# A change to a kernel

A Trainium2 kernel in raw Bass. Each change is traced through the code before it is run; then its result is given, and at the end why.

## The inputs

From the reference program:

~~~python
kernel_name = 'mk_adaln_d2_jaxref_r8_0af8b9'
~~~

The reference program's inputs, by name, type and shape:

~~~text
L0_attn_x: float32 [4, 1024, 128]
L0_attn_qkv_w: float32 [128, 384]
L0_attn_qkv_b: float32 [384]
L0_attn_out_w: float32 [128, 128]
L0_attn_out_b: float32 [128]
L0_attn_proj: float32 [16, 8, 64]
L0_ffn_Wr: float32 [128, 64]
L0_ffn_br: float32 [64]
L0_ffn_Wup: float32 [64, 128, 32]
L0_ffn_bup: float32 [64, 32]
L0_ffn_Wgate: float32 [64, 128, 32]
L0_ffn_bgate: float32 [64, 32]
L0_ffn_Wdown: float32 [64, 32, 128]
L0_ffn_bdown: float32 [64, 128]
L0_c: float32 [4, 128]
L0_wmod: float32 [128, 768]
L1_attn_W_qkv: float32 [384, 128]
L1_attn_W_out: float32 [128, 128]
L1_attn_b_out: float32 [128]
L1_ffn_w_gate: float32 [352, 128]
L1_ffn_w_up: float32 [352, 128]
L1_ffn_w_down: float32 [128, 352]
L1_c: float32 [4, 128]
L1_wmod: float32 [128, 768]
~~~

## The kernel

This version passes the check below. Parts that the changes do not touch are left out, as marked.

~~~python
from contextlib import ExitStack
import concourse.bass as bass
from concourse import mybir
F32 = mybir.dt.float32
F16 = mybir.dt.float16
BF16 = mybir.dt.bfloat16
U32 = mybir.dt.uint32
ALU = mybir.AluOpType
ACT = mybir.ActivationFunctionType
AX = mybir.AxisListType
ds = bass.ds
P = 128
NB = 4
L = 1024
T = NB * L
ST = 512
# ... lines 17 to 19 left out
E, HH = 64, 32
GS, NG = 64, T // 64
BUDGET = NG * 16
EBLK = E * HH // P
# ... lines 24 to 26 left out
I_FF = 352
NBLK = [128, 128, 96]
QW = 6 * P + I_FF
class Chain:
    def __init__(self, eng, sem, turn=None, per=0, first=0):
        self.eng, self.sem, self.turn, self.per, self.n, self.first = eng, sem, turn, per, 0, first
    def __call__(self, ins):
        self.n += 1
        ins.then_inc(self.sem, 1)
        base = 0 if self.turn is None else self.turn * self.per
        self.eng.wait_ge(self.sem, base + self.first + self.n)
# ... lines 38 to 54 left out
    return nc.vector.scalar_tensor_tensor(blocks(w["xn"][:, 0:n]), blocks(src), 1.0 - 2.0 ** -24,
                                          by_block(w["rc"][:, 0:n // 16]), ALU.mult, ALU.mult)
# ... lines 57 to 61 left out
    xn, m = w["xn"][:, 0:n], w["m"][:, 0:n]
# ... lines 63 to 67 left out
    xn = w["xn"][:, 0:n]
    step(nc.vector.tensor_tensor(xn, xn, w["m"][:, 0:n], ALU.subtract))
    return nc.vector.tensor_tensor(blocks(dst), blocks(xn), by_block(w["sc"][:, 0:n // 16]), ALU.mult)
SCALE_STEPS = 1
def fp4_quant(nc, step, src, dst, n, w):
    step(fp4_normalise(nc, step, src, n, w))
    step(fp4_grid(nc, step, n, w))
# ... lines 75 to 81 stand in the diff
    with ctx:
        def sb(name, shape, dt=F32):
            return ctx.enter_context(nc.sbuf_tensor(name, shape, dt))
        def scoped(stage):
            taken = []
# ... lines 87 to 97 left out
            def sem(name):
                taken.append(stage.enter_context(nc.semaphore(name)))
                return taken[-1]
            stage.callback(clear)
            return sem, stand
        banks = ctx.enter_context(nc.psum_tensor("bank", [P, 8, ST], F32))
        bank = [banks[:, i, :] for i in range(8)]
        XT = sb("XT", [P, T])
        Hhi, Hlo = sb("Hhi", [P, T], F16), sb("Hlo", [P, T], F16)
# ... lines 107 to 123 left out
        RS = sb("RS", [P, T // 2])
        keys = sb("keys", [P, T // 2])
        F2f = sb("F2", [P, T // 2])
# ... lines 127 to 129 left out
        Wd = sb("Wd", [P, EBLK, P])
        bu, bg = sb("bu", [P, EBLK]), sb("bg", [P, EBLK])
        bd = [sb(f"bd{j}", [P, P], F16) for j in "hl"]
        spread = sb("spread", [P, EBLK, P], F16)
# ... lines 134 to 138 left out
        with ExitStack() as tmp:
            sem, stand = scoped(tmp)
            def tb(name, shape, dt=F32):
                return tmp.enter_context(nc.sbuf_tensor("prep_" + name, shape, dt))
            NU = T // ST
# ... lines 144 to 149 left out
            sq = [tb(f"sq{i}", [P, ST]) for i in range(2)]
            rs, hf = ([tb(f"{n}{i}", [P, ST]) for i in range(4)] for n in ("rs", "hf"))
            xn = [tb(f"xn{i}", [P, ST]) for i in range(NU)]
            psT, psMod, cen, var = bank[0:2], bank[2], bank[3:6], bank[6:8]
            names = ("zero", "const", "mods", "load", "wo", "cw", "ce", "silu", "mod", "dve", "w", "xt", "xtd", "cen", "sq",
                     "var", "ln", "rs", "xn", "h", "hi", "lo")
            s_ = {n: sem("prep_" + n) for n in names}
            s_x = [sem(f"prep_x{i}") for i in range(NU)]
            n_load = {"mods": 0, "load": 0, "wo": 0}
            N_FIRST, N_CONST = 3, 15
            def upto(eng, name, n):
                if n > 0:
                    eng.wait_ge(s_[name], FIRST + n)
            def cols(u):
                return slice(u * ST, (u + 1) * ST)
            stand(dma=[s_[n] for n in n_load] + s_x)
            with nc.allow_non_contiguous_dma("small transposed weights"), nc.Block() as block:
                @block.sync
                def _(sp):
                    def load(which, dst, src):
                        sp.dma_start(dst, src).then_inc(s_[which], 16)
# ... lines 171 to 181 left out
                    upto(sp, "zero", 1)
# ... lines 183 to 185 left out
                    sp.wait_ge(s_["wo"], 16 + n_load["wo"])
                @block.gpsimd
                def _(pool):
# ... lines 189 to 209 left out
                    for part in range(2):
                        v = spread[E * part:E * part + E, :, :].rearrange("p k (a c) -> p k a c", c=HH)
                        step(nc.gpsimd.affine_select(out=v, in_=v, compare_op=ALU.is_equal, fill=0.0, base=0,
                                                     pattern=[[-4, EBLK], [-1, 4], [0, HH]], channel_multiplier=1))
                    assert step.n == N_CONST
                @block.scalar
                def _(act):
                    def square(u):
                        upto(act, "cen", u + 1)
                        upto(act, "var", u - 1)
                        nc.scalar.activation(sq[u % 2][:], cen[u % 3], ACT.Square).then_inc(s_["sq"], 1)
                    def inverse_root(u):
# ... lines 222 to 224 left out
                        nc.scalar.activation(rs[u % 4][:], var[u % 2], ACT.Ln, bias=eps_ln[:]).then_inc(s_["ln"], 1)
                        upto(act, "ln", u + 1)
                        nc.scalar.activation(rs[u % 4][:], rs[u % 4][:], ACT.Exp, scale=-0.5).then_inc(s_["rs"], 1)
# ... lines 228 to 249 left out
                def _(pe):
# ... lines 251 to 262 left out
                    def variance(u):
                        upto(pe, "sq", u + 1)
                        upto(pe, "ln", u - 1)
                        nc.tensor.matmul(var[u % 2], mean_w[:], sq[u % 2][:], start=True, stop=True).then_inc(s_["var"], 1)
# ... lines 267 to 285 left out
                def _(dve):
# ... lines 287 to 290 left out
                    def normalise(u):
                        upto(dve, "rs", u + 1)
                        nc.vector.tensor_tensor(xn[u][:], cen[u % 3], rs[u % 4][:], ALU.mult).then_inc(s_["xn"], 1)
# ... lines 294 to 341 left out
        SORTED_RUN = L // 2
        SORT_LOCAL = []
        size = 2
        while size <= SORTED_RUN:
            m = size // 2
            SORT_LOCAL.append((size, m > 1))
            while m > 1:
                SORT_LOCAL.append((m, False))
                m //= 2
            size *= 2
        MERGE = [(2 * SORTED_RUN >> i, i == 0) for i in range((2 * SORTED_RUN).bit_length() - 1)]
# ... lines 353 to 362 left out
        def sort_local(dve, a, stepped, base, pads, scores_in, first, last):
            held = HELD if a == 2 else None
            own = slice(a * SORTED_RUN, (a + 1) * SORTED_RUN)
            for i in range(first, last):
# ... lines 367 to 370 left out
                src = RS[:, own] if i == 0 else keys[:, own] if i == held else pads[(i + 1) % 2][:]
                dst = keys[:, own] if i + 1 in (len(SORT_LOCAL), held) else pads[i % 2][:]
                compare_exchange(dst, src, *SORT_LOCAL[i]).then_inc(stepped, 1)
        class Router:
            def __init__(self, tag, tmp, sem):
                def tb(name, shape):
                    return tmp.enter_context(nc.sbuf_tensor(f"{tag}_{name}", shape, F32))
                self.sq, self.xn, self.rs = (tb(n, [P, ST]) for n in ("sq", "xn", "rs"))
                self.hf = self.sq
                self.pr = tb("pr", [P, 4, E])
                self.mx, self.sm, self.rc = (tb(n, [P, 4]) for n in ("mx", "sm", "rc"))
                self.s = {n: sem(f"{tag}_{n}") for n in (
                    "cen", "sq", "xc", "var", "ln", "rs", "xn", "h", "hi", "lo", "r", "lg", "ex", "pr", "t", "td",
# ... lines 384 to 391 left out
            def variance(self, pe, ps, u):
                pe.wait_ge(*self.done(u, "sq"))
                nc.tensor.matmul(ps, mean_w[:], self.sq[:], start=True, stop=True).then_inc(self.s["var"], 1)
            def logits(self, pe, ps, s, u):
                pe.wait_ge(*self.done(u, "lo"))
                for k in range(4):
                    tk = slice(s * ST + k * P, s * ST + k * P + P)
# ... lines 399 to 406 left out
            def square(self, act, ps, u):
# ... lines 408 to 410 left out
                nc.scalar.activation(self.sq[:], ps, ACT.Square).then_inc(self.s["sq"], 1)
            def inverse_root(self, act, ps, u):
# ... lines 413 to 415 left out
                nc.scalar.activation(self.rs[:], ps, ACT.Ln, bias=eps_ln[:]).then_inc(self.s["ln"], 1)
                act.wait_ge(*self.done(u, "ln"))
                nc.scalar.activation(self.rs[:], self.rs[:], ACT.Exp, scale=-0.5).then_inc(self.s["rs"], 1)
# ... lines 419 to 426 left out
            def take_centred(self, dve, ps, u):
                if u > 0:
                    dve.wait_ge(*self.done(u - 1, "hi"))
                dve.wait_ge(*self.done(u, "sq"))
                nc.vector.tensor_copy(self.xn[:], ps).then_inc(self.s["xc"], 1)
            def normalise(self, dve, s, u):
                b = s // 2
                dve.wait_ge(*self.done(u, "xc"))
                dve.wait_ge(*self.done(u, "rs"))
                nc.vector.tensor_tensor(self.xn[:], self.xn[:], self.rs[:], ALU.mult).then_inc(self.s["xn"], 1)
# ... lines 437 to 439 left out
            def h_low(self, dve, s, u):
                own = slice(s * ST, (s + 1) * ST)
                dve.wait_ge(*self.done(u, "hi"))
                dve.wait_ge(*self.done(u, "h"))
                nc.vector.tensor_tensor(Hlo[:, own], self.hf[:], Hhi[:, own], ALU.subtract).then_inc(self.s["lo"], 1)
# ... lines 445 to 467 left out
        def causal_attention():
            NCH, NU = T // P, T // ST
            with ExitStack() as tmp:
                sem, stand = scoped(tmp)
                def tb(name, shape):
                    return tmp.enter_context(nc.sbuf_tensor("att_" + name, shape, F32))
# ... lines 474 to 484 left out
                pads = [sorting[:, i * SORTED_RUN:(i + 1) * SORTED_RUN] for i in range(2)]
# ... lines 486 to 496 left out
                s_ = {n: sem("att_" + n) for n in names}
                s_load = {n: sem("att_load_" + n) for n in ("w1", "wq", "ew", "wg", "wr")}
                n_load = dict.fromkeys(s_load, 16)
                rt = Router("att_rt", tmp, sem)
# ... lines 501 to 513 left out
                with nc.allow_non_contiguous_dma("small transposed weights"), nc.Block() as block:
                    @block.sync
                    def _(sp):
                        def load(which, dst, src):
                            sp.dma_start(dst, src).then_inc(s_load[which], 16)
# ... lines 519 to 523 left out
                        sp.wait_ge(s_["wzero"], FIRST + 1)
# ... lines 525 to 535 left out
                        for n in s_load:
                            sp.wait_ge(s_load[n], n_load[n])
# ... lines 538 to 551 left out
                    def _(pe):
                        def project(s):
                            cols = slice(s * ST, (s + 1) * ST)
                            for i in range(4):
                                tk = slice(s * ST + i * P, s * ST + i * P + P)
# ... lines 557 to 562 left out
                        def tokens(t):
                            return slice(t % 4 * P, t % 4 * P + P)
                        def features(t):
# ... lines 566 to 568 left out
                            for i in range(4):
                                for r in range(4):
                                    rows, p = slice(32 * r, 32 * r + 32), 2 * r + i % 2
# ... lines 572 to 576 left out
                        def keys_by_token(t):
                            s = t // 4
                            pe.wait_ge(*feats_out(t + 1))
                            for r in range(4):
                                rows = slice(32 * r, 32 * r + 32)
# ... lines 582 to 588 left out
                        def scores(t, g):
# ... lines 590 to 595 left out
                            for i in range(4):
                                r = 2 * g + i // 2
                                for half in range(2):
                                    rows = slice(64 * half, 64 * half + 64)
# ... lines 600 to 662 left out
                        def chunk(t):
# ... lines 664 to 666 left out
                            if ph == 2 and s > 0:
                                pe.wait_ge(*rt.done(s - 1, "xc"))
                            if ph == 3 and s + 1 < NU:
                                pe.wait_ge(s_["qke"], FIRST + 2 * s + 4)
                            if ph == 0 and s > 1:
                                pe.wait_ge(*rt.done(s - 2, "td"))
# ... lines 673 to 677 left out
                            if ph == 2 and s > 0:
                                pe.wait_ge(*rt.done(s - 1, "ln"))
                            if ph == 3:
                                if s + 1 < NU:
                                    pe.wait_ge(s_["vd"], FIRST + s + 2)
                                if s > 0:
                                    pe.wait_ge(*rt.logits_taken(s - 1))
# ... lines 685 to 702 left out
                            if ph == 1 and s > 0:
                                pe.wait_ge(s_["xu"], FIRST + s)
                                rt.centre(pe, psX[0], s - 1, s - 1)
# ... lines 706 to 709 left out
                            if ph == 3 and s > 0:
                                rt.scores_back(pe, psX[0], s - 1)
                            if t + 1 < NCH:
                                keys_by_token(t + 1)
                            if ph == 1 and s > 0:
                                pe.wait_ge(s_["cd"], FIRST + t)
                                rt.variance(pe, psM, s - 1)
                            if ph == 0 and s > 0:
                                out_proj(s - 1)
                            if ph == 2 and s > 0:
# ... lines 720 to 723 left out
                                rt.logits(pe, psM, s - 1, s - 1)
# ... lines 725 to 734 left out
                    def _(act):
# ... lines 736 to 773 left out
                        def chunk(t):
# ... lines 775 to 778 left out
                            if ph == 3 and s > 0:
                                rt.exponent(act, s - 1)
                            for r in range(4):
                                if t + 1 < NCH:
                                    features(t + 1, r)
                                if ph == 2 and s > 0 and r == 1:
                                    rt.h_high(act, s - 1, s - 1)
# ... lines 786 to 788 left out
                            if ph == 1 and s > 0:
                                rt.square(act, psX[0], s - 1)
# ... lines 791 to 794 left out
                            if ph == 1 and s > 0:
                                rt.inverse_root(act, psM, s - 1)
# ... lines 797 to 809 left out
                    def _(dve):
# ... lines 811 to 847 left out
                        def add_x(s):
                            cols = slice(s * ST, (s + 1) * ST)
                            dve.wait_ge(s_["yd"], FIRST + s + 1)
                            nc.vector.tensor_tensor(XT[:, cols], XT[:, cols], yt[:], ALU.add).then_inc(s_["xu"], 1)
                        def sort(t, part):
                            if t in SORTS:
                                a, first, n = SORTS[t]
                                cut = [n * i // 4 for i in range(5)]
                                sort_local(dve, a, s_[f"sort{a}"], FIRST, pads, (rt.done(2 * a + 1, "td"),),
                                           first + cut[part], first + cut[part + 1])
                            if t in MERGES:
                                first, n = MERGES[t]
                                pair = (keys[:, 0:2 * SORTED_RUN], mg[:])
                                for i in range(first + n * part // 4, first + n * (part + 1) // 4):
                                    if i == 0:
                                        for a in range(2):
                                            dve.wait_ge(s_[f"sort{a}"], FIRST + len(SORT_LOCAL))
                                    dve.wait_ge(s_["mg"], FIRST + i)
                                    compare_exchange(pair[(i + 1) % 2], pair[i % 2], *MERGE[i]).then_inc(s_["mg"], 1)
                        prepare = Chain(dve, s_["w1"], first=FIRST)
                        def weights(t):
# ... lines 869 to 891 left out
                            if t in (10, 11):
                                half = slice((t - 10) * E * HH // 2, (t - 9) * E * HH // 2)
# ... lines 894 to 901 left out
                        def chunk(t):
# ... lines 903 to 909 left out
                            if ph == 2 and s > 0:
                                rt.normalise(dve, s - 1, s - 1)
                            if ph == 3 and s > 0:
                                rt.divide_by_sum(dve, s - 1)
# ... lines 914 to 918 left out
                            if ph == 2 and s > 0:
                                rt.h_low(dve, s - 1, s - 1)
                            sort(t, 3)
                            if ph == 1 and s > 0:
                                rt.take_centred(dve, psX[0], s - 1)
                            if ph == 2:
# ... lines 925 to 928 left out
                                if s > 0:
                                    rt.less_maximum(dve, psM, s - 1)
                            if ph == 3 and s > 0:
                                rt.take_scores(dve, psX[0], s - 1, s - 1)
                            weights(t)
                        values(0)
                        for t in range(NCH):
                            chunk(t)
                        divide(NCH - 1)
# ... lines 938 to 947 stand in the diff
            s_W, s_hh, s_dn = ([sem(f"ex_{n}{j}") for j in range(4)] for n in ("W", "hh", "dn"))
            s_pg = [[sem(f"ex_pg{i}{part}") for part in "ab"] for i in range(2)]
            s_pp = sem("ex_pp")
            s_D, s_dd, s_rec, s_y, s_x = (sem("ex_" + n) for n in ("D", "dd", "rec", "y", "x"))
            s_cen, s_sq, s_var, s_ln, s_rs, s_xn, s_h, s_hi, s_lo = (
                sem("ex_" + n) for n in ("cen", "sq", "var", "ln", "rs", "xn", "h", "hi", "lo"))
            def upto(eng, s, n):
                if not isinstance(n, int) or n > 0:
                    eng.wait_ge(s, FIRST + n)
            def tiles(eng, tile):
                tile(0, 0, 0, None)
                route_done(eng, 1)
                with eng.Fori(0, NB - 1) as r:
                    tile(r * 2 + 1, 1, r, r)
                    tile(r * 2 + 2, 0, r + 1, r)
                tile(NT - 1, 1, NB - 1, NB - 1)
# ... lines 964 to 970 stand in the diff
                        sp.wait_ge(s_hh[i], FIRST + t * 4 + j + 1)
                route_done(sp, load)
                with sp.Fori(0, NT - 1) as t:
                    for j in range(NJ):
                        for part in range(2):
                            buffer_used(t, j, part)
                            load(t + (j + 2) // NJ, (j + 2) % NJ, part)
                for j in range(NJ - 2):
                    for part in range(2):
                        buffer_used(NT - 1, j, part)
                        load(NT - 1, j + 2, part)
# ... lines 982 to 990 stand in the diff
                    upto(pe, s_xn, t)
                    nc.tensor.matmul(psC[:, :], centre_w[:], XT[:, ds(t * ST, ST)], start=True,
                                     stop=True).then_inc(s_cen, 1)
                def variance(t):
                    upto(pe, s_sq, t + 1)
                    nc.tensor.matmul(psV[:, :], mean_w[:], sq[:], start=True, stop=True).then_inc(s_var, 1)
                def tile(t, j, b, before):
                    cols = ds(t * ST, ST)
                    if before is None:
                        route_done(pe, 0)
                    for k in range(EBLK + AHEAD):
                        if k < EBLK:
                            upto(pe, s_hh[k % 4], t * 4 + k // 4)
                            nc.tensor.matmul(psW[k % 4][:, :], spread[:, k, :], F2[:, cols], start=True,
# ... lines 1005 to 1014 left out
                        if k >= AHEAD:
                            n = k - AHEAD
                            upto(pe, s_hh[n % 4], t * 4 + n // 4 + 1)
                            nc.tensor.matmul(psY[j][:, :], Wd[:, n, :], hh[n % 4][:], start=False,
                                             stop=n == EBLK - 1).then_inc(s_dn[n % 4], 1)
# ... lines 1020 to 1027 left out
            def on_act(act):
                def normal(t, b):
                    upto(act, s_cen, t + 1)
                    nc.scalar.activation(sq[:], psC[:, :], ACT.Square).then_inc(s_sq, 1)
                    upto(act, s_var, t + 1)
                    nc.scalar.activation(rs[:], psV[:, :], ACT.Ln, bias=eps_ln[:]).then_inc(s_ln, 1)
                    upto(act, s_ln, t + 1)
                    nc.scalar.activation(rs[:], rs[:], ACT.Exp, scale=-0.5).then_inc(s_rs, 1)
                    upto(act, s_xn, t + 1)
                    act.nop(nofuse=True)
                    nc.scalar.activation(Hhi[:, ds(t * ST, ST)], xn[:], ACT.Identity,
                                         bias=mod[:, 1, 0, ds(b, 1)],
                                         scale=mod[:, 1, 1, ds(b, 1)]).then_inc(s_hi, 1)
# ... lines 1041 to 1046 left out
            def on_dve(dve):
                def normalise(t, b):
                    upto(dve, s_rs, t + 1)
                    upto(dve, s_hi, t)
                    nc.vector.tensor_tensor(xn[:], psC[:, :], rs[:], ALU.mult).then_inc(s_xn, 1)
                    upto(dve, s_xn, t + 1)
                    upto(dve, s_lo, t)
                    nc.vector.tensor_scalar(hf[:], xn[:], mod[:, 1, 1, ds(b, 1)], mod[:, 1, 0, ds(b, 1)],
                                            ALU.mult, ALU.add).then_inc(s_h, 1)
                def h_low(t):
                    own = ds(t * ST, ST)
                    upto(dve, s_hi, t + 1)
                    upto(dve, s_h, t + 1)
                    nc.vector.tensor_tensor(Hlo[:, own], hf[:], Hhi[:, own], ALU.subtract).then_inc(s_lo, 1)
                def tile(t, j, b, before):
                    cols = ds(t * ST, ST)
                    for k in range(EBLK):
# ... lines 1064 to 1074 stand in the diff
                            nc.vector.tensor_scalar(rec[0][:], psD[:, :], FS * 1e-6, WS, ALU.add,
                                                    ALU.mult).then_inc(s_dd, 1)
                        if k in (2, 4, 6, 8):
                            part = slice((k // 2 - 1) * P, k // 2 * P)
                            upto(dve, s_dd, t + 1)
                            nc.vector.reciprocal(rec[1][:, part], rec[0][:, part]).then_inc(s_rec, 1)
                        if before is not None and k == 13:
                            normalise(t - 1, before)
                        if before is not None and k == EBLK - 1:
# ... lines 1084 to 1086 left out
                    nc.vector.tensor_tensor(y[:], psY[j][:, :], rec[1][:], ALU.mult).then_inc(s_y, 1)
                    upto(dve, s_y, t + 1)
                    nc.vector.scalar_tensor_tensor(XT[:, cols], y[:], mod[:, 0, 5, ds(b, 1)],
                                                   XT[:, cols], ALU.mult, ALU.add).then_inc(s_x, 1)
                tiles(dve, tile)
                normalise(NT - 1, NB - 1)
                h_low(NT - 1)
            return on_sp, on_pe, on_act, on_dve, on_pool, s_pg[0] + s_pg[1]
        def route():
# ... lines 1096 to 1110 stand in the diff
                def tb(name, shape, dt=F32):
                    return tmp.enter_context(nc.sbuf_tensor("so_" + name, shape, dt))
                other = tb("other", [P, W])
                gmin = tb("gmin", [P, 32])
                kk, th = tb("kk", [P, 16]), tb("th", [P, 16])
# ... lines 1116 to 1127 left out
                ends, nd = tb("ends", [P, 16], F16), tb("nd", [P, 16])
                below = tb("below", [P, P], F16)
                same_half = tb("same_half", [P, P], F16)
                first_half = tb("first_half", [P, P], F16)
                same_e = tb("same_e", [P, P], F16)
# ... lines 1133 to 1144 stand in the diff
                s_eq, s_pe, s_sel, s_ne = (sem("so_" + n) for n in ("eq", "pe", "sel", "ne"))
                s_fl, s_fd, s_vh, s_vo, s_cg, s_cgt, s_ends, s_ofs, s_f = (
                    sem("so_" + n) for n in ("fl", "fd", "vh", "vo", "cg", "cgt", "ends", "ofs", "f"))
                N_MASKS = 22
                last, LAST = NB - 1, T // ST - 1
                rt = Router("so_rt", tmp, sem)
                pads = [tb(f"pad{i}", [P, SORTED_RUN]) for i in range(2)]
                s_sort, s_held = sem("so_sort"), sem("so_held")
                def gate_taken(eng, m):
                    if m >= BY_DVE or m >= 0 and put_off(m):
                        eng.wait_ge(s_g, FIRST + copies(m + 1))
                    elif m >= 0:
                        eng.wait_ge(s_made, FIRST + kept(m + 1))
                s_f2 = [sem(f"so_f2{i}") for i in range(2)]
                def f2_cols(act, half, part):
                    cols = slice(half * W // 2, (half + 1) * W // 2)
                    src, s = ((fhi, s_f), (flo, s_fl))[part]
                    act.wait_ge(s, FIRST + half + 1)
                    for h in range(2):
                        dst = F2[E * part:E * part + E, half * T // 2:(half + 1) * T // 2].rearrange(
                            "p (c a t) -> p c a t", a=2, t=P)
                        act.dma_start(dst[:, :, h, :], src[E * h:E * h + E, cols].rearrange(
                            "p (c t) -> p c t", t=P)).then_inc(s_f2[half], 16)
                def route_done(eng, what):
# ... lines 1169 to 1176 stand in the diff
                        what(0, 1, 1)
                    elif eng is nc.tensor:
                        if what == 0:
                            eng.wait_ge(s_u, FIRST + ITEMS)
                            eng.wait_ge(s_g, FIRST + copies(ITEMS))
                        eng.wait_ge(s_f2[what], FIRST + 64)
# ... lines 1183 to 1189 stand in the diff
                    @block.gpsimd
                    def _(pool):
                        step = Chain(pool, s_pc, first=FIRST)
                        for m in (below, same_half, first_half, same_e, swap, zero32):
                            step(nc.gpsimd.memset(m[:], 0.0))
                        step(nc.gpsimd.iota(kk[:], pattern=[[1, 16]], base=0, channel_multiplier=0,
                                            allow_small_or_imprecise_dtypes=True))
                        a, z = slice(0, E), slice(E, P)
# ... lines 1198 to 1212 left out
                        for m in range(BY_DVE, ITEMS):
                            if put_off(m):
                                continue
                            i = kept(m)
                            pool.wait_ge(s_g, FIRST + copies(m + 1))
                            pool.wait_ge(s_store[i % NM], 16 + 16 * (i // NM))
                            nc.gpsimd.tensor_tensor(made[i % NM][:], u[i % NU_][:], g[(i - kept(BY_DVE)) % NGT][:],
# ... lines 1220 to 1222 left out
                    def _(act):
                        rt.square(act, bank[0], 0)
                        rt.inverse_root(act, bank[7], 0)
                        rt.h_high(act, LAST, 0)
                        rt.exponent(act, 0)
                        for m in range(ITEMS):
                            k, n = m % EBLK, m - BY_DVE
# ... lines 1230 to 1237 stand in the diff
                                    act.wait_ge(s_made, FIRST + i - NU_ + 1)
                                to_u, to_g = u[i % NU_], g[(i - kept(BY_DVE)) % NGT]
                            nc.scalar.activation(to_u, psU[m % 3][:, :], ACT.Silu, bias=bu[:, k:k + 1],
                                                 scale=1.0 / WS).then_inc(s_u, 1)
                            if n >= 0 or put_off(m):
                                act.wait_ge(s_G, FIRST + m + 1)
                                act.wait_ge(s_u, FIRST + m + 1)
                                if not put_off(m) and kept(m) - kept(BY_DVE) >= NGT:
# ... lines 1246 to 1252 stand in the diff
                        for i in range(2):
                            cols = slice(i * W // 2, (i + 1) * W // 2)
                            act.wait_ge(s_fd, FIRST + i + 1)
                            nc.scalar.activation(fhi[:, cols], other[:, cols], ACT.Identity, scale=FS).then_inc(s_f, 1)
                            f2_cols(act, i, 0)
# ... lines 1258 to 1260 left out
                    @block.sync
                    def _(sp):
                        def store(first, last):
                            for m in range(first, last):
                                tile = hidden[:, m // EBLK, :, :]
# ... lines 1266 to 1272 stand in the diff
                                    sp.dma_start(tile[:, slot(m), :], made[i % NM][:]).then_inc(s_store[i % NM], 16)
                        store(0, AT_SWAP)
                        sp.wait_ge(s_top, FIRST + 1)
                        sp.dma_start(other[0:E, :], key[1][E:P, :]).then_inc(s_sw, 16)
                        sp.dma_start(other[E:P, :], key[1][0:E, :]).then_inc(s_sw, 16)
                        store(AT_SWAP, ITEMS)
                        ex_sp(sp)
                    @block.tensor
                    def _(pe):
                        rt.centre(pe, bank[0], LAST, 0)
                        rt.variance(pe, bank[7], 0)
                        def up_and_gate(first, last):
                            for m in range(first, last):
                                tile, k = m // EBLK, m % EBLK
                                cols, w = slice(tile * ST, tile * ST + ST), slice(k * P, k * P + P)
# ... lines 1288 to 1295 left out
                        rt.logits(pe, bank[7], LAST, 0)
                        rt.scores_back(pe, bank[0], 0)
                        at = BY_DVE + AHEAD
                        up_and_gate(2, at)
                        pe.wait_ge(s_pc, FIRST + N_MASKS)
                        pe.wait_ge(*rt.done(0, "td"))
                        for r in range(ROUNDS):
# ... lines 1303 to 1305 left out
                            n = (r + 1) * IN_ROUNDS // ROUNDS - r * IN_ROUNDS // ROUNDS
# ... lines 1307 to 1322 left out
                        up_and_gate(at + 9, ITEMS)
                        ex_pe(pe)
                    @block.vector
                    def _(dve):
                        def rest(first, last):
                            sort_local(dve, 2, s_held, FIRST - HELD, pads, (), first, last)
                        n = HELD
                        for part, between in (
                                (lambda: rt.take_centred(dve, bank[0], 0), 4), (lambda: rt.normalise(dve, LAST, 0), 5),
                                (lambda: rt.h_low(dve, LAST, 0), 2), (lambda: rt.less_maximum(dve, bank[7], 0), 5),
                                (lambda: rt.divide_by_sum(dve, 0), 2), (lambda: rt.take_scores(dve, bank[0], LAST, 0), 2)):
                            rest(n, n + between)
                            n += between
                            part()
                        assert n == len(SORT_LOCAL)
                        made_n = 0
                        def products(n):
                            nonlocal made_n
                            for m in range(made_n, made_n + n):
                                if put_off(m):
                                    continue
                                k, i = m % EBLK, kept(m)
                                dve.wait_ge(s_G, FIRST + m + 1)
                                dve.wait_ge(s_u, FIRST + m + 1)
                                dve.wait_ge(s_store[i % NM], 16 + 16 * (i // NM))
                                nc.vector.scalar_tensor_tensor(made[i % NM][:], psG[m % 3][:, :], bg[:, k:k + 1],
                                                               u[i % NU_][:], ALU.add, ALU.mult).then_inc(s_made, 1)
                            made_n += n
                        step = Chain(dve, s_dve, first=FIRST)
                        for r, shift in enumerate(SHIFTS):
                            dve.wait_ge(s_pc, FIRST + N_MASKS)
# ... lines 1354 to 1360 stand in the diff
                        def exchange(size, flip, cols=slice(0, W)):
                            nonlocal cur, at
                            at = 1 - at
                            step(compare_exchange(key[at][:, cols], cur[:, cols], size, flip))
# ... lines 1365 to 1377 stand in the diff
                        dve.wait_ge(s_sw, FIRST + 32)
                        nc.vector.tensor_tensor(key[0][0:E, :], key[1][0:E, :], other[0:E, ::-1], ALU.max)
                        step(nc.vector.tensor_tensor(key[0][E:P, :], key[1][E:P, :], other[E:P, ::-1], ALU.min))
                        cur, at = key[0], 0
                        m = W
# ... lines 1383 to 1435 left out
                        for half in range(2):
                            cols, chunks = slice(half * W // 2, (half + 1) * W // 2), slice(8 * half, 8 * half + 8)
# ... lines 1438 to 1441 left out
                        for half in range(2):
                            cols = slice(half * W // 2, (half + 1) * W // 2)
# ... lines 1444 to 1448 left out
        def linear_attention(H32):
            EPS = 1e-6
            NT, CH = T // ST, ST // P
            with ExitStack() as tmp:
                sem, stand = scoped(tmp)
                def tb(name, shape):
                    return tmp.enter_context(nc.sbuf_tensor("la_" + name, shape, F32))
                qT = tb("qT", [P, T])
# ... lines 1457 to 1461 left out
                sq, rs, xn = (tb(n, [P, ST]) for n in ("sq", "rs", "xn"))
                names = ("one", "kv", "k", "v", "acc", "q", "qd", "kvd", "kT", "kTd", "M", "Md", "nd", "dn", "rd", "at",
                         "t", "ot", "x", "cen", "sq", "var", "ln", "rs", "xn", "h")
                s_ = {n: sem("la_" + n) for n in names}
                psKV, psQ, psA, psN, psS, psT, psC = bank[0:2], bank[2], bank[3], bank[4], bank[5], bank[6], bank[7]
                def upto(eng, name, n):
                    if n > 0:
                        eng.wait_ge(s_[name], FIRST + n)
# ... lines 1470 to 1473 left out
                with nc.Block() as block:
# ... lines 1475 to 1479 left out
                    def _(pe):
                        def keys_values(g):
                            upto(pe, "k", g - 1)
                            for i in range(2):
                                tk = slice((2 * g + i) * P, (2 * g + i + 1) * P)
# ... lines 1485 to 1496 left out
                        def queries(t):
                            upto(pe, "ln", max(0, t - t % 2 - 3 + t % 2))
                            upto(pe, "qd", t)
                            cols = slice(t * ST, (t + 1) * ST)
# ... lines 1501 to 1509 left out
                        def products(t):
                            b = t // 2
                            upto(pe, "Md", b + 1)
                            upto(pe, "qd", t + 1)
                            upto(pe, "at", t)
                            for c in range(CH):
                                q_c = qT[:, t * ST + c * P:t * ST + (c + 1) * P]
                                nc.tensor.matmul(psN[:, c * P:(c + 1) * P], q_c, kvo[b % 2][:, 0:P], start=True, stop=True)
                                m = nc.tensor.matmul(psS[:, c:c + 1], q_c, kvo[b % 2][:, P:P + 1], start=True, stop=True)
                            m.then_inc(s_["nd"], 1)
# ... lines 1520 to 1530 left out
                        def variance(t):
                            upto(pe, "sq", t + 1)
                            upto(pe, "ln", t)
                            upto(pe, "qd", min(NT, t + 4 - t % 2) if t % 2 == 0 else min(NT, t + 4))
                            nc.tensor.matmul(psQ, mean_w[:], sq[:], start=True, stop=True).then_inc(s_["var"], 1)
                        def turn(b, p, pp):
# ... lines 1537 to 1549 left out
                            if p is not None:
                                products(2 * p)
# ... lines 1552 to 1556 left out
                            if p is not None:
                                products(2 * p + 1)
# ... lines 1559 to 1573 left out
                    def _(act):
# ... lines 1575 to 1588 left out
                        def square(t):
                            upto(act, "cen", t + 1)
                            upto(act, "var", t)
                            nc.scalar.activation(sq[:], psC, ACT.Square).then_inc(s_["sq"], 1)
                        def inverse_root(t):
                            upto(act, "var", t + 1)
                            upto(act, "xn", t)
                            nc.scalar.activation(rs[:], psQ, ACT.Ln, bias=eps_ln[:]).then_inc(s_["ln"], 1)
                            upto(act, "ln", t + 1)
                            nc.scalar.activation(rs[:], rs[:], ACT.Exp, scale=-0.5).then_inc(s_["rs"], 1)
# ... lines 1599 to 1631 left out
                    def _(dve):
# ... lines 1633 to 1663 left out
                        def add_x(t):
                            own = slice(t * ST, (t + 1) * ST)
                            upto(dve, "ot", t + 1)
                            nc.vector.tensor_tensor(XT[:, own], XT[:, own], ot[t % 2][:], ALU.add).then_inc(s_["x"], 1)
                        def normalise(t):
                            upto(dve, "rs", t + 1)
                            upto(dve, "h", t)
                            nc.vector.tensor_tensor(xn[:], psC, rs[:], ALU.mult).then_inc(s_["xn"], 1)
# ... lines 1672 to 1697 left out
        def fp4_network():
            CH = ST // P
            NT = T // ST
            with ExitStack() as tmp:
                sem, stand = scoped(tmp)
                def tb(name, shape, dt=F32):
                    return tmp.enter_context(nc.sbuf_tensor("ff_" + name, shape, dt))
                hs, xq, xqT = tb("hs", [P, ST]), tb("xq", [P, ST]), tb("xqT", [P, ST])
                sg = [tb(f"sg{i}", [P, I_FF]) for i in range(2)]
                hh, hq = tb("hh", [P, CH * I_FF]), tb("hq", [P, CH * I_FF])
# ... lines 1708 to 1718 left out
                s_hs, s_T1, s_xq, s_T2, s_e2, s_GU, s_sg, s_m, s_T3, s_e3, s_hq, s_Y, s_xo, s_T4, s_e4, s_out, s_dve = (
                    sem("ff_" + n) for n in ("hs", "T1", "xq", "T2", "e2", "GU", "sg", "m", "T3", "e3", "hq", "Y", "xo",
                                             "T4", "e4", "out", "dve"))
                s_xn, s_hn, s_round, s_grid = (sem("ff_" + n) for n in ("xn", "hn", "round", "grid"))
                def upto(eng, s, n):
                    if not isinstance(n, int) or n > 0:
                        eng.wait_ge(s, FIRST + n)
# ... lines 1726 to 1730 left out
                with nc.Block() as block:
# ... lines 1732 to 1854 left out
                    def _(dve):
# ... lines 1856 to 1876 left out
                        def quantise_hidden(t):
                            upto(dve, s_hq, t)
                            fp4_divide(nc, hh[:], CH * I_FF, work_h[t % 2]).then_inc(s_hn, 1)
# ... lines 1880 to 1922 left out
                            nc.gpsimd.tensor_tensor(w["xn"][:], w["xn"][:], w["m"][:], ALU.subtract).then_inc(s_grid, 1)
                            pool.wait_ge(s_grid, FIRST + t + 1)
                            upto(pool, s_T3, t * 3)
                            nc.gpsimd.tensor_tensor(blocks(hq[:]), blocks(w["xn"][:]), by_block(w["sc"][:]),
                                                    ALU.mult).then_inc(s_hq, 1)
                    @block.sync
                    def _(sp):
                        for t in range(NT):
                            sp.wait_ge(s_e4, FIRST + t + 1)
                            sp.dma_start(out_t[t * CH:(t + 1) * CH].rearrange("c p d -> p c d"), ot[:]).then_inc(s_out, 16)
                        sp.wait_ge(s_out, 16 + NT * 16)
# ... lines 1934 to 1960 left out
~~~

## The check

Each version is built for the chip and then run in the instruction-level simulator with its race detector on. The run must end, and the outputs must be finite and agree with the reference within bounds. A version can fail by a data race, a semaphore race, a deadlock, NaN or inf, wrong values, a read of memory that it has not written, or a refusal by the build. The simulator fills memory that was never written with NaN and refuses most reads of bytes that still belong to an earlier tile.

## Change 1, to the kernel above

~~~diff
--- before.py
+++ after.py
@@ -75,7 +75,7 @@
     return fp4_scale(nc, step, dst, n, w)
 def program(nc, x, qkv_w, qkv_b, out_w, out_b, proj, Wr, br, Wup, bup, Wgate, bgate, Wdown, bdown,
             c0, wmod0, W_qkv1, W_out1, b_out1, w_gate, w_up, w_down, c1, wmod1, out):
-    hidden = nc.dram_tensor("hidden", (P, T // ST, EBLK // 4 * 5, ST), F32, kind="Internal").ap()
+    hidden = nc.dram_tensor("hidden", (P, T // ST, EBLK // 2 * 3, ST), F32, kind="Internal").ap()
     x_t = x.rearrange("b (s p) d -> (b s) p d", p=P)
     out_t = out.rearrange("b (s p) d -> (b s) p d", p=P)
     ctx = ExitStack()
@@ -938,10 +938,10 @@
                         add_x(NU - 1)
         def experts(sem, ug, spare, route_done):
             NT, AHEAD, NJ = T // ST, 2, EBLK // 4
-            pg = [ug[:, 5 * i:5 * i + 5, :] for i in range(2)]
-            parts = (slice(0, 2), slice(2, 5))
-            hh, rec = [ug[:, 10 + i, :] for i in range(4)], [ug[:, 14, :], spare[4]]
-            y = spare[5]
+            pg = [ug[:, 6 * i:6 * i + 6, :] for i in range(2)]
+            parts = (slice(0, 3), slice(3, 6))
+            rec, y = [ug[:, 12, :], ug[:, 13, :]], ug[:, 14, :]
+            hh = spare[4:8]
             sq, rs, xn, hf = spare[0:4]
             psW, psY, psD = bank[0:4], bank[4:6], bank[6]
             psC, psV = bank[7], bank[6]
@@ -964,7 +964,7 @@
             def on_sp(sp):
                 def load(t, j, part):
                     own = parts[part]
-                    sp.dma_start(pg[j % 2][:, own, :], hidden[:, ds(t, 1), 5 * j + own.start:5 * j + own.stop, :].rearrange(
+                    sp.dma_start(pg[j % 2][:, own, :], hidden[:, ds(t, 1), 6 * j + own.start:6 * j + own.stop, :].rearrange(
                         "p t k c -> p (t k) c")).then_inc(s_pg[j % 2][part], 16)
                 def buffer_used(t, j, part):
                     for i in (2 * part, 2 * part + 1):
@@ -982,9 +982,10 @@
             def on_pool(pool):
                 for t in range(NT):
                     for j in range(NJ):
-                        pool.wait_ge(s_pg[j % 2][1], 16 + 16 * (t * 2 + j // 2 + 1))
-                        own = pg[j % 2]
-                        nc.gpsimd.tensor_tensor(own[:, 3, :], own[:, 3, :], own[:, 4, :], ALU.mult).then_inc(s_pp, 1)
+                        for part in range(2):
+                            pool.wait_ge(s_pg[j % 2][part], 16 + 16 * (t * 2 + j // 2 + 1))
+                            u, g = (pg[j % 2][:, 3 * part + i, :] for i in (1, 2))
+                            nc.gpsimd.tensor_tensor(u, u, g, ALU.mult).then_inc(s_pp, 1)
             def on_pe(pe):
                 def centre(t):
                     upto(pe, s_x, t + 1)
@@ -1064,11 +1065,11 @@
                         four, i = k // 4, k % 4
                         if i in (0, 2):
                             dve.wait_ge(s_pg[four % 2][i // 2], 16 + 16 * (t * 2 + four // 2 + 1))
-                        if i == 3:
-                            upto(dve, s_pp, t * 4 + four + 1)
+                        if i in (1, 3):
+                            upto(dve, s_pp, t * 8 + 2 * four + i // 2 + 1)
                         upto(dve, s_W[k % 4], t * 4 + k // 4 + 1)
                         upto(dve, s_dn[k % 4], t * 4 + k // 4)
-                        nc.vector.tensor_tensor(hh[i][:], pg[four % 2][:, i, :], psW[k % 4][:, :],
+                        nc.vector.tensor_tensor(hh[i][:], pg[four % 2][:, i // 2 * 3 + i % 2, :], psW[k % 4][:, :],
                                                 ALU.mult).then_inc(s_hh[k % 4], 1)
                         if k == 1:
                             upto(dve, s_D, t + 1)
@@ -1096,15 +1097,15 @@
             ITEMS = T // ST * EBLK
             SHIFTS = (27, 23, 19, 15, 11, 7, 3, 0)
             ROUNDS = len(SHIFTS)
-            AT_SWAP = len(SORT_LOCAL) + 2 * len(MERGE) + 2 * len(MERGE)
+            AT_LOCAL, AT_HALF, AT_SWAP = 32, 45, 72
             BY_DVE = AT_SWAP + 10
-            IN_ROUNDS, AHEAD = 12, 9
-            NU_, NGT, NM = 9, 6, 4
-            put_off = lambda m: m % 4 == 3
-            puts = lambda m: m // 4
-            kept = lambda m: m - m // 4
+            IN_ROUNDS, AHEAD = 14, 12
+            NU_, NGT, NM, NOFF = 9, 6, 4, 4
+            put_off = lambda m: m % 2 == 1
+            puts = lambda m: m // 2
+            kept = lambda m: m - m // 2
             copies = lambda m: puts(min(m, BY_DVE)) + max(m - BY_DVE, 0)
-            slot = lambda m: m % EBLK // 4 * 5 + m % 4
+            slot = lambda m: m % EBLK // 2 * 3 + m % 2
             W = T // 2
             with ExitStack() as tmp:
                 sem, stand = scoped(tmp)
@@ -1133,12 +1134,12 @@
                 swap = tb("swap", [P, P], F16)
                 ug = tb("ug", [P, NU_ + NGT, ST])
                 u, g = [ug[:, i, :] for i in range(NU_)], [ug[:, NU_ + i, :] for i in range(NGT)]
-                off = [tb(f"off{i}", [P, 2, ST]) for i in range(2)]
+                off = [tb(f"off{i}", [P, 2, ST]) for i in range(NOFF)]
                 made = [tb(f"made{i}", [P, ST]) for i in range(NM)]
                 psU, psG = bank[1:4], bank[4:7]
                 s_U, s_G, s_u, s_g, s_made = (sem(f"so_{n}") for n in ("U", "G", "u", "g", "made"))
                 s_store = [sem(f"so_store{i}") for i in range(NM)]
-                s_off = [sem(f"so_off{i}") for i in range(2)]
+                s_off = [sem(f"so_off{i}") for i in range(NOFF)]
                 fhi, flo = tb("fhi", [P, W], F16), tb("flo", [P, W], F16)
                 s_pc, s_dve, s_top = sem("so_pc"), sem("so_dve"), sem("so_top")
                 s_sw, s_cnt, s_tot = sem("so_sw"), sem("so_cnt"), sem("so_tot")
@@ -1169,8 +1170,8 @@
                     if eng is nc.sync:
                         for i in range(NM):
                             eng.wait_ge(s_store[i], 16 + 16 * (kept(ITEMS) // NM))
-                        for i in range(2):
-                            eng.wait_ge(s_off[i], 16 + 16 * (puts(ITEMS) // 2))
+                        for i in range(NOFF):
+                            eng.wait_ge(s_off[i], 16 + 16 * (puts(ITEMS) // NOFF))
                         what(0, 0, 0)
                         what(0, 0, 1)
                         what(0, 1, 0)
@@ -1183,7 +1184,7 @@
                     elif eng is nc.vector and what == 0:
                         eng.wait_ge(s_made, FIRST + kept(ITEMS))
                 ex_sp, ex_pe, ex_act, ex_dve, ex_pool, s_pg = experts(
-                    sem, ug, [t[:] for t in (rt.sq, rt.rs, rt.xn, pads[0])] + [off[0][:, i, :] for i in range(2)],
+                    sem, ug, [t[:] for t in (rt.sq, rt.rs, rt.xn, pads[0], *made)],
                     route_done)
                 stand(dma=s_store + s_off + s_pg)
                 with nc.allow_low_precision("counts up to 2048, exact in float16"), nc.Block() as block:
@@ -1230,8 +1231,8 @@
                             act.wait_ge(s_U, FIRST + m + 1)
                             if put_off(m):
                                 i = puts(m)
-                                act.wait_ge(s_off[i % 2], 16 + 16 * (i // 2))
-                                to_u, to_g = off[i % 2][:, 0, :], off[i % 2][:, 1, :]
+                                act.wait_ge(s_off[i % NOFF], 16 + 16 * (i // NOFF))
+                                to_u, to_g = off[i % NOFF][:, 0, :], off[i % NOFF][:, 1, :]
                             else:
                                 i = kept(m)
                                 if i >= NU_:
@@ -1246,7 +1247,7 @@
                                     act.wait_ge(s_made, FIRST + kept(m) - NGT + 1)
                                 nc.scalar.activation(to_g, psG[m % 3][:, :], ACT.Identity,
                                                      bias=bg[:, k:k + 1]).then_inc(s_g, 1)
-                            if n == 20:
+                            if n == AHEAD + IN_ROUNDS - 1:
                                 act.wait_ge(s_vh, FIRST + 1)
                                 act.dma_start(vv[0:E, 1:2], vv[E:P, 0:1]).then_inc(s_vo, 16)
                                 act.dma_start(vv[E:P, 1:2], vv[0:E, 0:1]).then_inc(s_vo, 16)
@@ -1266,7 +1267,8 @@
                                 if put_off(m):
                                     i = puts(m)
                                     sp.wait_ge(s_g, FIRST + copies(m + 1))
-                                    sp.dma_start(tile[:, slot(m):slot(m) + 2, :], off[i % 2][:]).then_inc(s_off[i % 2], 16)
+                                    sp.dma_start(tile[:, slot(m):slot(m) + 2, :], off[i % NOFF][:]).then_inc(
+                                        s_off[i % NOFF], 16)
                                 else:
                                     i = kept(m)
                                     sp.wait_ge(s_made, FIRST + i + 1)
@@ -1354,7 +1356,7 @@
                             nc.vector.tensor_scalar(bits[:, r, :], kk[:], float(1 << shift), None, ALU.mult)
                         for i in range(len(SORT_LOCAL)):
                             sort_local(dve, last, s_sort, FIRST, pads, (rt.done(0, "td"),), i, i + 1)
-                            products((i + 1) * 38 // len(SORT_LOCAL) - made_n)
+                            products((i + 1) * AT_LOCAL // len(SORT_LOCAL) - made_n)
                         dve.wait_ge(s_sort, FIRST + len(SORT_LOCAL))
                         dve.wait_ge(s_held, FIRST + len(SORT_LOCAL) - HELD)
                         cur, at = key[0], 0
@@ -1365,13 +1367,13 @@
                             cur = key[at]
                         for i, (size, flip) in enumerate(MERGE):
                             exchange(size, flip, slice(2 * SORTED_RUN, W))
-                            products(38 + 15 * (i + 1) // len(MERGE) - made_n)
+                            products(AT_LOCAL + (AT_HALF - AT_LOCAL) * (i + 1) // len(MERGE) - made_n)
                         assert at == 0
                         exchange(W, True)
                         products(3)
                         for i, (size, _) in enumerate(MERGE):
                             exchange(size, False)
-                            products(min(56 + 29 * (i + 1) // (len(MERGE) - 1), AT_SWAP) - made_n)
+                            products(min(AT_HALF + 3 + (AT_SWAP - AT_HALF - 3) * (i + 1) // (len(MERGE) - 1), AT_SWAP) - made_n)
                         assert at == 1
                         nc.vector.drain().then_inc(s_top, 1)
                         products(BY_DVE - made_n)
~~~

### Trace

1. The diff in order.
- `hidden` grows from 20 to 24 slots per tile.
- `experts`: `pg` becomes two groups of 6 in `ug`, with `parts` (0:3),(3:6). `rec` and `y` move to ug[12], ug[13] and ug[14], and `hh` to `spare[4:8]`.
- `load`: hidden offset 6*j.
- `on_pool`: two products per group, two waits on `s_pg`, twice the `s_pp` increments.
- DVE tile: `s_pp` wait at i=1 and i=3, new pg index.
- Constants: AT_LOCAL, AT_HALF, AT_SWAP=72, BY_DVE=82, IN_ROUNDS 14, AHEAD 12, NOFF 4, `put_off` every second item, new `slot`.
- `off` and `s_off` become four.
- `route_done` waits on four `s_off`; `spare` gets `*made`.
- ACT off ring is modulo 4, and the `vv` DMAs move to n==25.
- SP store uses the modulo 4 ring.
- DVE `products` schedule.

2. Layout in DRAM. EBLK = 64*32/128 = 16, ITEMS = 128. `slot`: m=0→0, m=1→1 (writes 1,2), m=2→3, m=3→4 (4,5), m=15→22 (22,23). All 24 slots are written once, inside the shape. The load for j=3, part 1 takes 21:24. Group j holds items 4j..4j+3 as product, u, g, product, u, g. The DVE index `i // 2 * 3 + i % 2` gives 0,1,3,4: the products and the u slots. Pool multiplies 1 by 2 and 4 by 5. The values are right.

3. `s_pp`. Pool increments 2 per j, 8 per t. DVE at t=0, four=0, i=1 waits for 1; i=3 waits for 2; t=7, four=3, i=3 waits for 56+6+1+1=64, the total of 8*8. Each wait names exactly its own product. Pool products are issued in the same order; both their inputs come from DMA, so no Pool instruction reads another's output.

4. Can a reload of pg overtake Pool's read of the g slot? `buffer_used(t, j, part)` waits on `s_hh[2*part]` and `s_hh[2*part+1]`. The second was incremented after DVE's `s_pp` wait, so after Pool had read g and written u. The same chain protects Pool's new wait on `s_pg[...][0]`: the next 16 on that semaphore cannot be issued before Pool's wait has passed. Each wait therefore sees the full count of one DMA, as the Trainium skill's DMA page demands. Last trip: t=7, j=3 waits for 16+16*16, which is 8*2 loads per buffer. This closes.

5. New aliases. `hh` is now `made[0..3]`, last read by the SP store DMAs. DVE's first hh write (k=0) follows `dve.wait_ge(s_pg[0][0], ...)`. That load is issued only after SP waited on all `s_store[i]`, 16+16*(64//4)=272. kept(128)=64, so 16 stores per slot: the count is right. The stores are complete before the overwrite, even for DVE, which itself waits only for `s_made`. `rec` and `y` lie in g[3], g[4], g[5]: last read by Pool products, whose `s_made` precedes the stores just named. The first `rec[0]` write is at k==1, after the same `s_pg` wait. `pg` reaches ug[0:12], all u and g[0..2]; the same chain covers them. ug has 9+6=15 rows, all used. `hh` no longer overlaps ug, and `off` is no longer reused. `spare` has 8 entries and the slice 4:8 is the four `made`.

6. Counting. Even m: kept(m)=m/2, odd m: puts(m)=(m-1)/2. copies(2)=1 for m=1; copies(82)=41; copies(83)=42 for m=82; copies(128)=41+46=87. ACT increments `s_g` on 41 odd items below 82 and on all 46 from 82. Equal. The g ring index starts at kept(82)=41; the ACT guard at kept(m)-41>=6 waits for item i-6 made. Right. `s_off`: 64 puts over 4 is 16 each; ACT at i=4 (m=9) waits 32, the first store from that buffer. Right.

7. DVE schedule. SORT_LOCAL has 1+...+9=45 entries, MERGE 10. Local sorting ends at 45*32//45=32. Half merge: 32+13=45. Then 48. Full merge: i=8 gives 48+24=72, i=9 min(74,72)=72. No negative count. After the drain: 10 more, giving 82=BY_DVE, so all DVE products are made.

8. Deadlock at the swap? SP does `store(0, 72)` then waits for `s_top`. DVE needs up to item 71 before the drain. Item 70 needs `made` of i=31, stored by SP before its wait; odd item 71 uses off buffer 35%4=3, needing the store of item 63. Nothing needs a store of item 72 or later. After `s_top`, SP issues two DMAs without blocking and resumes at 72, so DVE's items 72..80 get their slots.

9. Deadlock in the rounds? PE runs to at=82+12=94 before the rounds. Items from 82 are drained by ACT and Pool, with stores by SP. The rounds bring 14 more: 108. ACT pauses for `s_vh` after m=107, the last of them, exactly as the former 20 = 9+12-1. PE can issue three further items while ACT is paused, since the PSUM ring has three banks. The hidden PE lines 1307 to 1322 advance from `at`; the printed `up_and_gate(at + 9, ITEMS)` starts at 117 if `at` has reached 108. It stays in range.

10. Do DVE and Pool increments of `s_made` mix? DVE's last kept item is 80 (i=40), Pool's first is 82 (i=41). PE may issue 82 once 79 is taken, while 80 may still be pending. Pool's printed waits, `s_g` at 42 and `s_store[1]` for i=37, do not order it behind i=40. Formerly the pair was 94 and 96, with the same gap in the printed lines. Lines 1198 to 1212, just before the Pool loop, are left out and can hold the ordering wait. If it is `s_made` at kept(BY_DVE), it adapts. If it went through `gate_taken(..., BY_DVE - 1)`, item 81 is now put off and it would wait on `s_g` instead. This stays a residual risk, not a printed fault.

11. Space. `off` grows by 2*2*512*4 = 8 KiB per partition. Printed pieces of the route (ug 30, off 16, made 8, other 8, pads 4, fhi and flo 8, Router about 7 KiB) and the shared tensors (XT 16, Hhi and Hlo 16, RS, keys and F2 24, Wd 8, spread 4 KiB) come near 150 KiB. The rest is left out, so the total cannot be formed; the usable limit is about 208 KiB.

12. Legality. Pool's operands are SBUF only. The `hh` product reads one PSUM operand and writes SBUF fp32; the off store is [P,2,512] on both sides. All fine.

13. Weighing. No printed line yields a fault. The riskiest new access is DVE writing `hh` into `made` while the last stores might still read it; `dve.wait_ge(s_pg[four % 2][i // 2], ...)`, behind SP's `s_store` waits, closes it. The remaining doubts are the unseen guard between DVE and Pool on `s_made`, and the 8 KiB. The forecast is a pass.

Verdict before the run: it passes the check (chance of passing: 80 in 100).

### Result

The version passed the check. It also gave the right result on a Trainium2 chip.

## Why change 1 passed

A near version deadlocked:

~~~text
DeadlockException: Deadlock detected!
simulate(): machine quiescent with 50 timeline(s) still parked — deadlock:
  core 0 I-6653: parked on SemWait { wait: SyncWait { sync_type: semaphore, id: 193, ant_name: Some("so_g"), wait_mode: sem_ge_imm, wait_value: Some(65), wait_reg: None }, receive_overhead_ns: 8 }
  core 0 I-7320: parked on SemWait { wait: SyncWait { sync_type: semaphore, id: 215, ant_name: Some("so_vh"), wait_mode: sem_ge_imm, wait_value: Some(2), wait_reg: None }, receive_overhead_ns: 4 }
[cut]
~~~

From that version to this one:

~~~diff
--- before.py
+++ after.py
@@ -1248,5 +1248,5 @@
                                 nc.scalar.activation(to_g, psG[m % 3][:, :], ACT.Identity,
                                                      bias=bg[:, k:k + 1]).then_inc(s_g, 1)
-                            if n == 20:
+                            if n == AHEAD + IN_ROUNDS - 1:
                                 act.wait_ge(s_vh, FIRST + 1)
                                 act.dma_start(vv[0:E, 1:2], vv[E:P, 0:1]).then_inc(s_vo, 16)
~~~

The easiest place to break is ACT's blocking wait for `s_vh` inside its item loop. ACT runs in order, so every later bank drain waits behind it. This change raises `AHEAD` and `IN_ROUNDS` to 12 and 14, so PE's items run through 82+12+14-1 = 107 by the end of the rounds. `if n == AHEAD + IN_ROUNDS - 1:` gives n = 25, m = 107, so ACT drains every one of those items before it waits.

The near version kept `if n == 20:`, which is m = 102. There ACT had raised `so_g` to only 1+copies(103) = 63. I-7320, waiting for `so_vh` at 2 (`FIRST + 1`, so FIRST is 1), is ACT's wait. I-6653 waits for `so_g` at 65 = 1+copies(105). That is likely Pool at m = 104, whose wait is `pool.wait_ge(s_g, FIRST + copies(m + 1))`. PE likely parks at item 106, whose bank needs item 103 copied (64), so items 106 and 107 of the rounds are not issued. The rounds then cannot end and `s_vh` never arrives; the lines that raise it are left out, so this link is likely.

The rule comes from the code: an in-order engine may wait for a result only after its own share of that result's inputs. The older constants gave 9+12-1 = 20, so the literal was right before.

The trace in hindsight. The forecast was right. Step 9 decided it: it placed the `s_vh` wait after m = 107, the last item of the rounds, and recovered the old 20 as 9+12-1. Step 9 guessed at the left-out lines that advance `at`, and step 10 left the order between DVE's last `s_made` increment (item 80) and Pool's first (item 82) open because the lines before Pool's loop are left out. The pass shows that the simulator saw no race there. Step 11 could not form the space total; the build settles that the extra 8 KiB fits.

To carry over. When a change raises how many items are issued before and during a phase, recompute every literal item index at which an in-order engine waits for that phase's result: it must have drained every item whose bank an item of the phase needs, and having drained the last item the phase includes is enough.
